# A change to a kernel

A Trainium2 kernel in raw Bass. Each change is traced through the code before it is run; then its result is given, and at the end why.

## The inputs

The reference program's inputs, by name, type and shape:

~~~text
x: float32 [2, 512, 128]
ctx_1024: float32 [2, 77, 128]
g_xattn: float32 [4]
g_ffn: float32 [4]
L0_xattn_Wq: float32 [128, 128]
L0_xattn_Wk: float32 [128, 128]
L0_xattn_Wv: float32 [128, 128]
L0_xattn_Wp: float32 [128, 128]
L0_xattn_focusing_factor: float32 []
L0_ffn_norm_weight: float32 [128]
L0_ffn_router_weight: float32 [16, 128]
L0_ffn_router_bias: float32 [16]
L0_ffn_fc1_weight: float32 [16, 512, 128]
L0_ffn_fc1_bias: float32 [16, 512]
L0_ffn_fc2_weight: float32 [16, 128, 512]
L0_ffn_fc2_bias: float32 [16, 128]
L1_xattn_Wq: float32 [128, 128]
L1_xattn_Wk: float32 [128, 128]
L1_xattn_Wv: float32 [128, 128]
L1_xattn_Wo: float32 [128, 128]
L1_xattn_pre_g: float32 [128]
L1_xattn_pre_b: float32 [128]
L1_xattn_ln_g: float32 [128]
L1_xattn_ln_b: float32 [128]
L1_ffn_Wq: float32 [128, 128]
L1_ffn_bq: float32 [128]
L1_ffn_Wk: float32 [128, 128]
L1_ffn_bk: float32 [128]
L1_ffn_Wv: float32 [128, 128]
L1_ffn_bv: float32 [128]
L1_ffn_Wo: float32 [128, 128]
L1_ffn_bo: float32 [128]
L1_ffn_Wg: float32 [128, 8]
L1_ffn_bg: float32 [8]
L1_ffn_W1: float32 [8, 128, 512]
L1_ffn_b1: float32 [8, 512]
L1_ffn_W2: float32 [8, 512, 128]
L1_ffn_b2: float32 [8, 128]
L1_ffn_g1: float32 [128]
L1_ffn_be1: float32 [128]
L1_ffn_g2: float32 [128]
L1_ffn_be2: float32 [128]
L2_xattn_W_q: float32 [128, 128]
L2_xattn_W_k: float32 [128, 128]
L2_xattn_W_v: float32 [128, 128]
L2_xattn_W_o: float32 [128, 128]
L2_xattn_b_o: float32 [128]
L2_ffn_router_w: float32 [128, 9]
L2_ffn_router_b: float32 [9]
L2_ffn_w1: float32 [8, 128, 512]
L2_ffn_w2: float32 [8, 512, 128]
L3_xattn_ln_gamma: float32 [128]
L3_xattn_ln_beta: float32 [128]
L3_xattn_w_q: float32 [128, 1024]
L3_xattn_w_kv: float32 [128, 2048]
L3_xattn_w_out: float32 [1024, 128]
L3_xattn_b_out: float32 [128]
L3_xattn_gate: float32 [1]
L3_ffn_w_router: float32 [128, 8]
L3_ffn_w1: float32 [8, 128, 512]
L3_ffn_b1: float32 [8, 512]
L3_ffn_w2: float32 [8, 512, 128]
L3_ffn_b2: float32 [8, 128]
~~~

## The kernel

This version passes the check below. Parts that the changes do not touch are left out, as marked.

~~~python
from contextlib import ExitStack
import numpy as np
import concourse.bass as bass
from concourse import mybir
F32 = mybir.dt.float32
BF16 = mybir.dt.bfloat16
U32 = mybir.dt.uint32
ALU = mybir.AluOpType
ACT = mybir.ActivationFunctionType
AX = mybir.AxisListType
P = 128
D = 128
B = 2
N = 512
T = B * N
NT = T // P
HT = NT // B
C = 77
F = 512
FC = F // P
SLOTS = 64
E0 = 16
E = 8
PAIRS = E0 // 2
KEEP = 5
EPS = 1e-5
RING = 6
# ... lines 28 to 35 left out
LATER = BLOCKS - E
ROWS = BLOCKS * P + N
NEG = -3.0e38
W_PARTS = [("ctxT", B * C), ("L0_WqT", D), ("L0_WkT", D), ("L0_WvT", D), ("L0_WpT", D), ("L0_routerT", E0),
           ("L1x_Wq", D), ("L1x_Wk", D), ("L1x_Wv", D), ("L1x_Wo", D),
           ("L1f_Wq", D), ("L1f_WqR", D), ("L1f_Wk", D), ("L1f_WkR", D), ("L1f_Wv", D), ("L1f_Wo", D),
# ... lines 42 to 53 stand in the diff
    for name, n in parts:
        out[name] = (at, n)
        at += n
    return out, at
W_AT, W_COLS = columns(W_PARTS)
W_FIRST = W_AT["L1x_Wq"][0]
R_AT, R_COLS = columns(R_PARTS)
C_AT, C_COLS = columns(C_PARTS)
C_FIRST = C_AT["cos"][0]
def shape_constants():
    c = np.zeros((P, C_COLS), np.float32)
    def put(name, a):
        at, n = C_AT[name]
        c[0:a.shape[0], at:at + n] = a
    p = np.arange(P)
    put("ident", np.eye(P))
    put("mask16", p[:, None] // 8 == np.arange(16)[None])
    put("mask8", p[:, None] // 16 == np.arange(8)[None])
    put("mask2", p[:, None] // 64 == np.arange(2)[None])
    put("blocks", p[:, None] // 8 == p[None] // 8)
    put("order8", np.tile(7 - np.arange(8), (P, 1)))
    put("order9", np.tile(8 - np.arange(9), (P, 1)))
    inv = 1.0 / 10000.0 ** (np.arange(0, 8, 2, dtype=np.float32) / np.float32(8))
    freqs = np.arange(N, dtype=np.float32)[:, None] * inv.astype(np.float32)[None]
    emb = np.concatenate([freqs, freqs], -1).astype(np.float32)
# ... lines 79 to 85 stand in the diff
            sel[2 * pair + m // SLOTS, pair, m] = 1
    put("pairsel", sel.reshape(E0, PAIRS * P))
    def halves(m):
# ... lines 89 to 94 stand in the diff
    put("later", np.tile(np.arange(LATER), (P, 1)))
    put("fills", np.tile(P * (1 + np.arange(3)), (P, 1)))
    put("spare", BLOCKS * P + P * np.arange(HT)[None] + p[:, None])
    return c
def build(nc, wpack, rpack, cpack, ones_in, ctx_rows, x_in, up0, up, b_l0, b2_l1, b2_l3, scratch, rows, out):
    with ExitStack() as ctx:
# ... lines 101 to 103 left out
        def sem(name):
            if name not in sems:
                sems[name] = ctx.enter_context(nc.semaphore(name))
            return sems[name]
# ... lines 108 to 111 left out
        B0 = sb("B0", [E0, D + 1])
        B2 = sb("B2", [E, 2, D])
        RINGW = sb("RINGW", [P, RING, UPW])
        X = sb("X", [P, NT, D])
        XH = sb("XH", [P, NT, D])
        HTR = sb("HTR", [P, T])
        Y = sb("Y", [P, NT, D])
        YT = sb("YT", [P, T])
        ACC = sb("ACC", [P, NT, D])
# ... lines 121 to 125 left out
        REC = sb("REC", [P, 4, 8])
# ... lines 127 to 131 left out
        GM = sb("GM", [P, NT, 16])
        GR = sb("GR", [P, NT, 16])
        GC = sb("GC", [P, NT, 16])
        GS = sb("GS", [P, NT, 16])
# ... lines 136 to 138 left out
        TMP = sb("TMP", [P, N])
        TMP2 = sb("TMP2", [P, N])
# ... lines 141 to 144 left out
        SM = sb("SM", [P, 64])
        BIG = sb("BIG", [P, 22528])
        PS = ctx.enter_context(nc.psum_tensor("PS", [P, 8, 512], F32))
        def w(name, a=0, b=None):
            at, n = W_AT[name]
            return Wt[:, at + a:at + (n if b is None else b)]
        def r(name, rows=P):
            at, n = R_AT[name]
            return Rt[0:rows, at:at + n]
        def c(name, rows=P):
            at, n = C_AT[name]
            return Ct[0:rows, at:at + n]
        ident = c("ident")
        big_at = [0]
        def big(rows, cols, dt=F32):
# ... lines 160 to 166 left out
        FW = B * D + B * N
        FALL = [big(P, FW) for _ in range(2)]
        FPARTS = ((C, 0, B * D), (P, B * D, B * D + N), (P, B * D + N, FW))
        FT = [[a[0:rows, lo:hi] for a in FALL] for rows, lo, hi in FPARTS]
# ... lines 171 to 181 left out
        S0 = big(P, NT * T, BF16).rearrange("p (t s) -> p t s", t=NT)
        S0T = big(P, PAIRS * T, BF16).rearrange("p (q t) -> p q t", q=PAIRS)
        XP = big(P, NT * 3 * D, BF16).rearrange("p (t i d) -> p t i d", t=NT, i=3)
        WP = big(P, NT * 48, BF16).rearrange("p (t i e) -> p t i e", t=NT, i=3)
        XET = YT
        GSL = big(P, PAIRS)
        HST = [XH[:, n * HT:n * HT + HT, :] for n in range(B)]
        YP = big(P, PAIRS * 3 * D, BF16).rearrange("p (q i d) -> p q i d", q=PAIRS, i=3)
# ... lines 190 to 209 left out
        CROSS = {1: cross_buffers(16592, 0, 1, 8, 1), 2: cross_buffers(FC * N * 2, 0, 2, 16, 1),
                 3: cross_buffers(FC * N * 2, 0, 3, 16, 8)}
# ... lines 212 to 214 left out
        VS = big(P, NT * 16 * 32).rearrange("p (t h d) -> p t h d", t=NT, h=16)
        flat_acc = ACC[:, :, :].rearrange("p t d -> p (t d)")
        PIE = [RINGW[:, j, 0:512].bitcast(BF16) for j in range(6)]
        PR = [a[:, n * N:(n + 1) * N] for a in (YT[:, :], flat_acc) for n in (0, 1)] + [big(P, N) for _ in range(4)]
# ... lines 219 to 224 stand in the diff
            big_at[0] = at
            return big(rows, cols)
        big_at[0] = 1024
        XT = [big(P, FC * P) for _ in range(2)]
# ... lines 229 to 233 left out
        YG = {kb: big_from(at, P, HT * 2 * D).rearrange("p (t i d) -> p t i d", t=HT, i=2) for kb, at in YG_AT.items()}
# ... lines 235 to 238 left out
        class Route:
            def __init__(self, b):
                a = RG[:, 256 * b:256 * b + 256]
                self.gate = [a[:, 0:4], a[:, 4:8]]
# ... lines 243 to 258 left out
        FS = sb("FS", [P, 3, 12])
        MPB = sb("MPB", [P, HT, 3, 4], BF16)
        def bc(ap, n, axis):
            a = ap.unsqueeze(axis)
            shape = list(a.shape)
            shape[axis] = n
            return a.to_broadcast(shape)
        def half(b):
            return slice(HT * b, HT * b + HT)
        def cols(b):
            return slice(N * b, N * b + N)
# ... lines 270 to 318 left out
            def do(self, ins):
                ins.then_inc(self.s, 1)
                self.n += 1
                self.eng.wait_ge(self.s, self.n)
            def settle(self, name):
                self.told[name] = self.told.get(name, 0) + 1
                self.eng.wait_ge(sem(name), self.told[name])
# ... lines 326 to 335 left out
        def _(sp):
# ... lines 337 to 346 left out
            def load_experts(lo, hi):
                for n in range(lo, hi):
                    if n >= RING:
                        sp.wait_ge(sem("expert_used"), n - RING + 1)
                    sp.dma_start(RINGW[:, n % RING, :], up0[n] if n < E0 else up[n - E0]).then_inc(sem(f"expert_loaded{n % RING}"), 16)
# ... lines 352 to 355 left out
            def spill(b, which):
                blocks = scratch[which].rearrange("(i j p) t -> i j p t", i=3, j=3)
                for n in range(3):
# ... lines 359 to 362 left out
                    sp.dma_start(to[:, :, cols(b)].rearrange("r p t -> p r t"), src).then_inc(sem(f"spilled{b}_{which}"), 16)
            def stack(b, which, heads, signal):
                rows = scratch[which].rearrange("(r h) t -> r h t", h=16)
                for lo, hi in ((0, 64), (64, 72)):
                    sp.dma_start((QS, KS)[which][lo:hi, heads, cols(b)], rows[lo:hi, heads, cols(b)]).then_inc(sem(signal), 16)
            first, rest, every = slice(0, 4), slice(4, 16), slice(0, 16)
            sp.wait_ge(sem("scattered"), 2)
# ... lines 370 to 380 left out
            for g in range(8):
                sp.wait_ge(sem("max_rows"), g + 1)
                b, h0 = g // 4, 4 * (g % 4)
                sp.dma_start(QS[72:75, h0:h0 + 4, cols(b)], MT[g % 2]).then_inc(sem(f"max_stacked{g % 2}"), 16)
# ... lines 385 to 388 left out
            def load_block(n):
# ... lines 390 to 399 left out
                else:
                    sp.wait_ge(sem("expert_used"), E0)
# ... lines 402 to 429 left out
            for b in range(B):
                sp.wait_ge(sem("x_final"), b + 1)
                sp.dma_start(out[:, half(b), :], X[:, half(b), :]).then_inc(sem("stored"), 16)
            sp.wait_ge(sem("stored"), 16 * B)
        @block.gpsimd
        def _(pool):
# ... lines 436 to 462 left out
            pool.wait_ge(sem("xn_ready"), 2)
# ... lines 464 to 489 left out
            def cross_units(k, heads):
# ... lines 491 to 493 left out
                for u in range(NT * heads // 8):
# ... lines 495 to 502 left out
                    nc.gpsimd.tensor_tensor(s, s, bc(REC[:, u % 4, :], C, 2), ALU.mult).then_inc(sem("x_p_normed"), 1)
# ... lines 504 to 511 left out
            def dispatch(k, b, t):
                for i in range(2):
                    at = bass.IndirectOffsetOnAxis(ap=ROUTE[b].slot_int[:, i, t:t + 1], axis=0)
                    nc.gpsimd.indirect_dma_start(rows[b], at, XH[:, HT * b + t, :], None).then_inc(sem(f"dispatched{b}"), 16)
# ... lines 516 to 594 left out
        def _(act):
            st = Steps(act, sem("act_step"))
            inputs_ready(act)
            nc.scalar.activation(IDB[:, :], ident, ACT.Copy).then_inc(sem("idb_ready"), 1)
# ... lines 599 to 601 left out
            def transposed(b, dst, scale=None, bias=None, bank=None):
                turns[0] += 1
                act.wait_ge(sem("tp_done"), turns[0])
                src = PS[:, 6 + b if bank is None else bank, :]
                if scale is None:
                    ins = nc.scalar.activation(dst[:, cols(b)], src, ACT.Copy)
                else:
                    ins = nc.scalar.activation(dst[:, cols(b)], src, ACT.Identity, bias=bias, scale=scale)
                ins.then_inc(sem("tr_ready"), 1)
# ... lines 611 to 632 left out
            def cross_vw(k, n, units):
# ... lines 634 to 637 left out
                nc.scalar.activation(x["vw"][:, b, u, 3:5, :], PS[:, 7, 0:2 * D].rearrange("p (i d) -> p i d", i=2),
                                     ACT.Copy).then_inc(sem("x_vw_ready"), 1)
            def cross_tiles(k, heads, chunks, scale, turn_in):
                x = CROSS[k]
                units = NT * heads // 8
                def q_out(b):
                    act.wait_ge(sem("x_q_done"), b + 1)
                    nc.scalar.activation(x["qc"][:, b, :], PS[:, 6 * b, :], ACT.Copy, scale=scale).then_inc(sem("x_q_ready"), 1)
# ... lines 646 to 653 left out
                for s in range(units + 3):
                    if s < units:
# ... lines 656 to 660 left out
                        for h in range(4, 8):
                            e = a[:, h * C:(h + 1) * C]
                            raw = e if k == 1 else PS[:, 2 * (s % 2) + 1, (h - 4) * C:(h - 3) * C]
                            ins = nc.scalar.activation(e, raw, ACT.Exp, bias=NTOP[:, s % 2, h:h + 1],
                                                       accum_out=REC[:, s % 4, h:h + 1])
                        ins.then_inc(sem("x_s_exp"), 1)
                    if s >= 3:
# ... lines 668 to 670 left out
                        for n, (lo, hi) in enumerate(((0, 3), (3, 5))):
                            act.wait_ge(sem("x_p_turned"), 2 * UNITS0[k] + 2 * u + n + 1)
                            nc.scalar.activation(x["pt"][u % 3][:, lo * P:hi * P], PS[:, 4 + n, 0:(hi - lo) * P], ACT.Copy)\
# ... lines 674 to 682 left out
                    if k > 1 and s == HALF_STEP + 1:
                        transposed(0, HTR)
                    if k > 1 and s == ROUTE_AT:
                        half_exp(k, 0)
            def half_exp(k, b):
                act.wait_ge(sem("router_shifted"), 1 + route(k, b) + 1)
                n = routed(k)
                nc.scalar.activation(GM[:, half(b), 0:n], GL[:, half(b), 0:n], ACT.Exp).then_inc(sem("router_exp"), 1)
# ... lines 691 to 697 stand in the diff
                for g in range(groups):
# ... lines 699 to 707 stand in the diff
            for b in range(B):
                transposed(b, QT)
            for b in range(B):
# ... lines 711 to 717 stand in the diff
            def router_exp(k, n):
                act.wait_ge(sem("router_shifted"), k + 1)
                nc.scalar.activation(GM[:, :, 0:n], GL[:, :, 0:n], ACT.Exp).then_inc(sem("router_exp"), 1)
            act.wait_ge(sem("ctx_turned"), 1)
            nc.scalar.activation(CTXN[:, :], PS[:, 5, 0:B * C], ACT.Identity, bias=w("pre_b"), scale=w("pre_g"))\
                .then_inc(sem("ctxn_ready"), 1)
            router_exp(0, E0)
# ... lines 725 to 731 stand in the diff
                    .then_inc(sem("slots_turned_ready"), 1)
            for q in range(PAIRS):
                act.wait_ge(sem("l0_hidden"), q + 1)
                if q >= 2:
                    act.wait_ge(sem("expert_used"), 2 * q - 2)
                for j in range(2):
                    for ch in range(FC):
                        at = ch * P + j * SLOTS
                        bias = RINGW[:, (2 * q + j) % RING, 2 * F + ch:2 * F + ch + 1]
                        ins = nc.scalar.activation(HST[q % 2][:, ch, j * SLOTS:(j + 1) * SLOTS],
                                                   PS[:, q % 2, at:at + SLOTS], ACT.Gelu, bias=bias)
# ... lines 743 to 747 left out
            slots_out(PAIRS - 1)
            def blocks(k, func):
                base = ALL * (k - 1)
                def rows_out(g):
                    act.wait_ge(sem("rows_turned"), 8 * (k - 1) + g + 1)
                    w = len(group_of(g)) * P
                    nc.scalar.activation(XT[g % 2][:, 0:w], PS[:, 0, 0:w], ACT.Copy).then_inc(sem("rows_turned_ready"), 1)
# ... lines 755 to 758 left out
                for n in range(ALL):
# ... lines 760 to 762 left out
                    else:
                        for ch in range(FC):
                            ins = nc.scalar.activation(HBLK[n % 2][:, ch, :], PS[:, 1 + n % 2, ch * P:(ch + 1) * P], func,
                                                       bias=RINGW[:, ring_slot(base + n), 2 * F + ch:2 * F + ch + 1])
# ... lines 767 to 774 left out
                    if k in GATED and n - 1 in COMB_AT:
                        b = COMB_AT.index(n - 1)
                        act.wait_ge(sem("comb_turned"), GATED[k] + b + 1)
                        nc.scalar.activation(COMBT[0:E, cols(b)], PS[0:E, 5, :], ACT.Copy).then_inc(sem("combt_ready"), 1)
# ... lines 779 to 785 left out
            for b in range(B):
                transposed(b, YT)
                act.wait_ge(sem("l1_wo"), b + 1)
                nc.scalar.activation(ACC[:, half(b), :], tiles(b), ACT.Gelu).then_inc(sem("l1_wo_gelu"), 1)
            for b in range(B):
                transposed(b, HTR)
                if b == 0:
                    for b2 in range(B):
                        clear = VS[:, half(b2), :, :].rearrange("p t h d -> p t (h d)")
                        nc.scalar.activation(clear, bc(c("cos"), HT, 1), ACT.Copy, scale=0.0).then_inc(sem("v_cleared"), 1)
                    for n in range(6):
                        act.wait_ge(sem("parted"), n + 1)
                        nc.scalar.activation(PIE[n][:, cols(0)], high(PARTS[n // 3][n % 3]), ACT.Copy).then_inc(sem("packed"), 1)
            def max_rows(g):
# ... lines 800 to 802 left out
                nc.scalar.activation(MT[g % 2], PS[0:12, 7, 0:256].bitcast(BF16), ACT.Copy).then_inc(sem("max_rows"), 1)
            def heads_copy(g):
# ... lines 805 to 807 left out
                nc.scalar.activation(OT[:, :], PS[:, 6, :], ACT.Copy).then_inc(sem("heads_copied"), 1)
# ... lines 809 to 835 left out
        def _(dve):
# ... lines 837 to 841 left out
            def ln_stats(b, src, shift=False):
# ... lines 843 to 849 left out
                if shift:
                    st.do(ins)
                    ins = v.tensor_scalar(LESS[:, half(b)], MV[:, half(b), 0], -1.0, None, ALU.mult)
                ins.then_inc(sem("ln_var"), 1)
                st.settle("ln_var")
            def ln_apply(b, src, earlier=0):
                dve.wait_ge(sem("ln_rstd"), norms[0] - earlier)
                for t in range(HT * b, HT * b + HT):
                    ins = v.tensor_scalar(XH[:, t, :], src[:, t, :], MV[:, t, 0:1], RS[:, t, 0:1],
                                          ALU.subtract, ALU.mult)
                return ins
            def ln(b, src):
                ln_stats(b, src)
                return ln_apply(b, src)
# ... lines 864 to 870 stand in the diff
                added = st.mark(v.tensor_copy(R, bc(order, groups, 2)))
# ... lines 872 to 877 stand in the diff
                            st.until(taken)
                        compared[s] = st.mark(v.tensor_tensor(G[:, 0:n - s, :], vt[:, 0:n - s, :], vt[:, s:n, :], ALU.is_ge))
                    if s > 1:
                        d, G = s - 1, (even, odd)[(s - 1) % 2]
                        st.until(max(compared[d], added))
                        added = st.mark(v.tensor_tensor(R[:, d:n, :], R[:, d:n, :], G[:, 0:n - d, :], ALU.add))
                        st.until(taken)
                        taken = st.mark(v.tensor_tensor(S[:, 0:n - d, :], S[:, 0:n - d, :], G[:, 0:n - d, :], ALU.subtract))
                st.until(taken)
                st.do(v.tensor_tensor(R, R, S, ALU.add))
# ... lines 888 to 893 left out
            def add_to_x(b, src, gate):
                st.do(v.scalar_tensor_tensor(out=X[:, half(b), :], in0=src, scalar=TG[:, gate:gate + 1],
                                             in1=X[:, half(b), :], op0=ALU.mult, op1=ALU.add))
            for b in range(B):
                ln_stats(b, X)
            for b in range(B):
                ln_apply(b, X, B - 1 - b).then_inc(sem("xh_ready"), 1)
                st.settle("xh_ready")
            inputs_ready(dve)
            for b in range(B):
                st.do(v.bn_stats(ST6[0:C, b, :], CX[:, b, :]))
                ins = v.bn_aggr(SM[0:C, 32 + 2 * b:34 + 2 * b], ST6[0:C, b, :])
# ... lines 906 to 908 left out
            for b in range(B):
                ins = v.tensor_scalar(CTXH[:, b, :], CX[:, b, :], SM[0:C, 32 + 2 * b:33 + 2 * b],
                                      SM[0:C, 40 + b:41 + b], ALU.subtract, ALU.mult)
            ins.then_inc(sem("ctx_normed"), 1)
# ... lines 913 to 945 stand in the diff
            dve.wait_ge(sem("l0_kv"), 1)
            for b in range(B):
                st.do(v.tensor_copy(VA[:, b, 0:D], PS[0:C, 1, b * D:(b + 1) * D]))
                st.do(v.memset(VA[:, b, D:D + 1], 1.0))
            focus_abs(0, PS[0:C, 0, 0:B * D].rearrange("p (b d) -> p b d", b=B), C, B)
            for b in range(B):
                dve.wait_ge(sem("l0_q"), b + 1)
                focus_abs(1 + b, tiles(4 + b), P, HT)
# ... lines 954 to 963 stand in the diff
                keep(1 + b, QF[:, half(b), :]).then_inc(sem("qf_ready"), 1)
                st.settle("qf_ready")
            for b in range(B):
                dve.wait_ge(sem("l0_sums"), b + 1)
                st.do(v.scalar_tensor_tensor(out=KVM[:, b, 0:D], in0=PS[:, 2 + b, 0:D], scalar=1.0 / N,
                                             in1=c("blocks"), op0=ALU.mult, op1=ALU.mult))
                st.do(v.tensor_scalar(SM[:, 24:25], PS[:, 2 + b, D:D + 1], 1.0 / C, None, ALU.mult))
                v.tensor_scalar(KVM[:, b, D:D + 16], c("mask16"), SM[:, 24:25], None, ALU.mult)\
                    .then_inc(sem("l0_state_ready"), 1)
                st.settle("l0_state_ready")
            for b in range(B):
# ... lines 975 to 979 left out
                v.tensor_tensor(Y[:, half(b), :].rearrange("p t (h i) -> p t h i", i=8),
                                y[:, :, 0:D].rearrange("p t (h i) -> p t h i", i=8), bc(z, 8, 3), ALU.mult)\
                    .then_inc(sem("y_ready"), 1)
                st.settle("y_ready")
            dve.wait_ge(sem("tg_ready"), 1)
            for b in range(B):
                dve.wait_ge(sem("l0_o"), b + 1)
# ... lines 987 to 995 stand in the diff
                if bias is None:
                    st.do(v.tensor_copy(gl, src))
                else:
                    st.do(v.tensor_tensor(gl, src, bc(bias, NT, 1), ALU.add))
                st.do(v.tensor_reduce(G1[:, :], gl, AX.X, ALU.max))
                v.tensor_tensor(gl, gl, bc(G1[:, :], n, 2), ALU.subtract).then_inc(sem("router_shifted"), 1)
                st.settle("router_shifted")
                dve.wait_ge(sem("router_exp"), k + 1)
                st.do(v.tensor_reduce(G1[:, :], GM[:, :, 0:n], AX.X, ALU.add))
                st.do(v.reciprocal(G1[:, :], G1[:, :]))
                st.do(v.tensor_tensor(GR[:, :, 0:n], GM[:, :, 0:n], bc(G1[:, :], n, 2), ALU.mult))
# ... lines 1007 to 1010 left out
            for n in range(SLOTS // 8):
# ... lines 1012 to 1014 left out
            st.do(v.tensor_tensor(LW, LW, LG, ALU.not_equal))
            st.do(v.tensor_tensor_scan(CUM, ONESR, LW, 0.0, ALU.mult, ALU.add))
            v.tensor_tensor(CUM, CUM, LW, ALU.mult).then_inc(sem("places_ready"), 1)
# ... lines 1018 to 1031 stand in the diff
            st.do(v.tensor_tensor(GS[:, :, :], GS[:, :, :], bc(G2[:, :], E0, 2), ALU.mult))
            split3([WP[:, :, i, :] for i in range(3)], GS[:, :, :], GM[:, :, :]).then_inc(sem("shares_ready"), 1)
            st.settle("shares_ready")
            dve.wait_ge(sem("shares_gathered"), 1)
            both = TMP[:, 0:6 * PAIRS].rearrange("p (q i j) -> p q i j", q=PAIRS, j=2)
            own = c("mask2").unsqueeze(1).unsqueeze(1).to_broadcast([P, PAIRS, 3, 2])
            gathered = PS[:, 7, 0:6 * PAIRS].rearrange("p (q i j) -> p q i j", q=PAIRS, j=2)
            st.do(v.tensor_tensor(both, gathered, own, ALU.mult))
            st.do(v.tensor_reduce(GSL[:, :], both.rearrange("p q i j -> p q (i j)"), AX.X, ALU.add))
            for q in range(PAIRS):
                dve.wait_ge(sem("expert_used"), 2 * q + 2)
                st.do(v.tensor_scalar(TMP[:, 0:D], PS[:, 3 - q % 2, 0:D], GSL[:, q:q + 1], None, ALU.mult))
                split3([YP[:, q, i, :] for i in range(3)], TMP[:, 0:D], TMP2[:, 0:D]).then_inc(sem("yp_ready"), 1)
                st.settle("yp_ready")
            def next_apply(b):
                ln_apply(b, X).then_inc(sem("xh_ready"), 1)
                st.settle("xh_ready")
            def level0_out(b):
                dve.wait_ge(sem("scattered"), b + 1)
# ... lines 1051 to 1054 left out
            def attended_bias(k, b):
                bias = r({2: "L2_bo", 3: "b_out"}[k])
                st.do(v.tensor_tensor(X[:, half(b), :], X[:, half(b), :], bc(bias, HT, 1), ALU.add))
            def cross_tiles(k, heads, tail, before):
# ... lines 1059 to 1061 left out
                for s in range(units + 6):
# ... lines 1063 to 1069 left out
                    if s < units:
# ... lines 1071 to 1080 left out
                        v.tensor_tensor(a[:, 0], raw[:, 0], bc(ntop[:, 0], C, 2), ALU.add).then_inc(sem("x_s_shifted"), 1)
                        st.settle("x_s_shifted")
                    if 1 <= s <= units:
# ... lines 1084 to 1091 left out
                        if k > 1 and u < OWN_NORMS:
                            dve.wait_ge(sem("x_sum_ready"), UNITS0[k] + u + 1)
                            v.tensor_tensor(a, a, bc(REC[:, u % 4, :], C, 2), ALU.mult).then_inc(sem("x_p_normed"), 1)
# ... lines 1095 to 1100 left out
                    if k == 1 and s == units + 4:
                        gain(0, "ln_g", "ln_b").then_inc(sem("xh_ready"), 1)
# ... lines 1103 to 1119 left out
            def route_shift(k, b):
# ... lines 1121 to 1128 left out
                v.tensor_tensor(gl, src, bc(top, n, 2), ALU.subtract).then_inc(sem("router_shifted"), 1)
                st.settle("router_shifted")
            def route_picks(k, b):
                ro, n = ROUTE[b], routed(k)
                gc, gm, gr = (a[:, half(b), 0:n] for a in (GC, GM, GR))
                order = c(f"order{n}")
# ... lines 1135 to 1151 left out
            def route_gates(k, b):
                ro, n = ROUTE[b], routed(k)
                gc, gm, scale = GC[:, half(b), 0:n], GM[:, half(b), 0:n], G2[:, half(b)]
# ... lines 1155 to 1161 left out
                if k in GATED:
                    st.do(v.tensor_tensor(gc, gm, ro.both, ALU.mult))
                    v.tensor_tensor(gc, gc, bc(scale, n, 2), ALU.mult).then_inc(sem("gates_dense"), 1)
# ... lines 1165 to 1189 left out
            def combine(k, b):
                ro = ROUTE[b]
                dve.wait_ge(sem(f"returned{b}"), 16 * 2 * HT * k)
                for i in range(2):
                    for t in range(HT):
                        to, y, gate = ACC[:, HT * b + t, :], YG[k, b][:, t, i, :], ro.gate[i][:, t:t + 1]
# ... lines 1196 to 1243 left out
            gain(1, "ln_g", "ln_b").then_inc(sem("xh_ready"), 1)
            st.settle("xh_ready")
            ln_stats(0, X)
            ln_apply(0, X).then_inc(sem("xh_ready"), 1)
# ... lines 1248 to 1251 left out
            for b in range(B):
                dve.wait_ge(sem("qk_done"), 2 * b + 1)
                for which in range(2):
# ... lines 1255 to 1257 left out
                    st.do(v.scalar_tensor_tensor(out=TMP[:, :], in0=PS[:, n, :], scalar=w(names[0]), in1=c("cos"),
                                                 op0=ALU.add, op1=ALU.mult))
                    st.do(v.scalar_tensor_tensor(out=TMP2[:, :], in0=PS[:, n + 1, :], scalar=w(names[1]), in1=c("sin"),
                                                 op0=ALU.add, op1=ALU.mult))
                    if b:
                        v.tensor_tensor(TURNED[which], TMP[:, :], TMP2[:, :], ALU.add).then_inc(sem("late_turned"), 1)
# ... lines 1264 to 1266 left out
                    v.tensor_tensor(parts[0], TMP[:, :], TMP2[:, :], ALU.add).then_inc(sem("parted"), 1)
# ... lines 1268 to 1271 left out
                if b == 0:
                    ln_apply(1, X).then_inc(sem("xh_ready"), 1)
# ... lines 1274 to 1277 left out
                v.tensor_tensor(VS[:, half(b), :, 0:8], PS[:, 4 + b, :].rearrange("p (t h i) -> p t h i", t=HT, i=8),
                                bc(r("bv"), HT, 1).rearrange("p t (h i) -> p t h i", i=8), ALU.add).then_inc(sem("v_ready"), 1)
# ... lines 1280 to 1288 left out
            def heads_out(g):
# ... lines 1290 to 1294 left out
                v.tensor_tensor(Y[:, half(b), 32 * g4:32 * g4 + 32].rearrange("p t (j i) -> p t j i", i=8),
                                o[:, :, :, 0:8], bc(rec, 8, 3), ALU.mult).then_inc(sem("heads_ready"), 1)
# ... lines 1297 to 1366 left out
            def finish(b):
                combine(3, b)
                v.scalar_tensor_tensor(out=X[:, half(b), :], in0=ACC[:, half(b), :], scalar=TG[:, 7:8],
                                       in1=X[:, half(b), :], op0=ALU.mult, op1=ALU.add).then_inc(sem("x_final"), 1)
# ... lines 1371 to 1374 left out
        def _(pe):
            mm, tp = nc.tensor.matmul, nc.tensor.transpose
            inputs_ready(pe)
            turns = {}
            def turn(m, b, src, ready, value, bank=None):
# ... lines 1380 to 1437 left out
            def cross_tiles(k, heads, chunks, wq, tm, norms):
# ... lines 1439 to 1441 left out
                def query(b):
                    mm(PS[:, 6 * b, :], wq, HTR[:, cols(b)], start=True, stop=True).then_inc(sem("x_q_done"), 1)
# ... lines 1444 to 1609 left out
            ins.then_inc(sem("l0_kv"), 1)
            for b in range(B):
                turn(0, b, XH, "xh_ready", b + 1)
            for b in range(B):
# ... lines 1614 to 1616 left out
                ins.then_inc(sem("l0_q"), 1)
            pe.wait_ge(sem("l0_k_ready"), 1)
            for b in range(B):
                mm(PS[:, 2 + b, 0:D + 1], KF[:, b, :], VA[:, b, 0:D + 1], start=True, stop=True).then_inc(sem("l0_sums"), 1)
# ... lines 1621 to 1639 left out
            for b in range(B):
                turned(3, b)
                mm(PS[0:E0, b, :], w("L0_routerT"), HTR[:, cols(b)], start=True, stop=True).then_inc(sem("l0_logits"), 1)
# ... lines 1643 to 1657 left out
            for t in range(NT):
                pe.wait_ge(sem("slots_ready"), t + 1)
# ... lines 1660 to 1666 left out
            pe.wait_ge(sem("gathered_ready"), 2)
# ... lines 1668 to 1682 left out
            def second0(q):
                y = 3 - q % 2
                pe.wait_ge(sem("l0_hidden_ready"), q + 1)
                if q >= 2:
                    pe.wait_ge(sem("yp_ready"), q - 1)
# ... lines 1688 to 1695 left out
            def gather_shares():
                pe.wait_ge(sem("shares_ready"), 1)
                pe.wait_ge(sem("x_kv_raw"), 1)
                for q in range(PAIRS):
                    for t in range(NT):
                        ins = mm(PS[:, 7, 6 * q:6 * q + 6], S0[:, t, q * P:(q + 1) * P], WP[:, t, :, 2 * q:2 * q + 2],
# ... lines 1702 to 1704 left out
            for q in range(PAIRS):
                if q + 1 < PAIRS:
                    if q >= 1:
                        pe.wait_ge(sem("l0_hidden_ready"), q)
                    hidden0(q + 1)
                slots_turn(q)
                second0(q)
                if q == 1:
# ... lines 1713 to 1727 stand in the diff
                turned(5, b)
                for j in range(HT):
                    ins = mm(PS[:, b, j * D:(j + 1) * D], tile_of(YT, b, j), w("L1x_Wo"), start=True, stop=True)
                ins.then_inc(sem("l1_wo"), 1)
            def keep_busy(bank, n):
                for _ in range(n):
                    mm(PS[:, bank, 0:N // 2], ident, c("cos")[:, 0:N // 2], start=True, stop=True)
            for b in range(B):
                turn(6, b, XH, "xh_ready", 6 + b + 1)
                turned(6, b)
                for which, names in enumerate((("L1f_Wq", "L1f_WqR"), ("L1f_Wk", "L1f_WkR"))):
                    if b and which:
                        pe.wait_ge(sem("parted"), 3)
                    for n, name in enumerate(names):
                        ins = mm(PS[:, QK_BANKS[b][which] + n, :], w(name), HTR[:, cols(b)], start=True, stop=True)
# ... lines 1743 to 1853 left out
def kernel(**inputs):
    import concourse.bacc as bacc
    from concourse.bass_utils import run_bass_kernel_spmd as run
    a = {n: np.asarray(x) for n, x in inputs.items()}
    turn = np.array([8 * (i // 8) + (i % 8 + 4) % 8 for i in range(D)])
    order = np.array([8 * (i % 16) + i // 16 for i in range(D)])
    def chunked(m):
        return m.reshape(-1, P, m.shape[1]).transpose(1, 0, 2).reshape(P, -1)
    def col(vec):
        return vec.reshape(-1, 1)
    parts = {
# ... lines 1865 to 1867 left out
        "L1f_Wq": a["L1_ffn_Wq"][:, order], "L1f_WqR": a["L1_ffn_Wq"][:, turn[order]], "L1f_Wk": a["L1_ffn_Wk"][:, order],
        "L1f_WkR": a["L1_ffn_Wk"][:, turn[order]], "L1f_Wv": a["L1_ffn_Wv"], "L1f_Wo": a["L1_ffn_Wo"], "L1f_Wg": a["L1_ffn_Wg"],
        "L2x_WqT": a["L2_xattn_W_q"].T, "L2x_Wk": a["L2_xattn_W_k"], "L2x_Wv": a["L2_xattn_W_v"], "L2x_Wo": a["L2_xattn_W_o"],
        "L2f_router": a["L2_ffn_router_w"],
        "L3x_wqT": chunked(a["L3_xattn_w_q"].T), "L3x_wk": a["L3_xattn_w_kv"][:, :1024], "L3x_wv": a["L3_xattn_w_kv"][:, 1024:],
# ... lines 1873 to 1885 stand in the diff
    }
    def experts(w1, w2, b1):
        n = w1.shape[0]
        second = w2.reshape(n, FC, P, D).transpose(0, 2, 1, 3).reshape(n, P, FC * D)
        return np.concatenate([w1, second, b1.reshape(n, FC, P).transpose(0, 2, 1)], 2)
    arrays = {
        "wpack": np.concatenate([parts[n] for n, _ in W_PARTS], 1),
        "rpack": np.concatenate([rows[n] for n, _ in R_PARTS])[None],
        "cpack": shape_constants(),
        "ones": np.full((3, 16 * T // 2), 0x3F803F80, np.uint32).view(np.float32),
# ... lines 1896 to 1899 left out
        "up": np.concatenate([experts(a["L1_ffn_W1"], a["L1_ffn_W2"], a["L1_ffn_b1"]),
                              experts(a["L2_ffn_w1"], a["L2_ffn_w2"], np.zeros((E, F), np.float32)),
# ... lines 1902 to 1910 left out
    rows = [nc.dram_tensor(f"rows{b}", (ROWS, D), F32).ap() for b in range(B)]
# ... lines 1912 to 1915 left out
~~~

## The check

Each version is built for the chip and then run in the instruction-level simulator with its race detector on. The run must end, and the outputs must be finite and agree with the reference within bounds. A version can fail by a data race, a semaphore race, a deadlock, NaN or inf, wrong values, a read of memory that it has not written, or a refusal by the build. The simulator fills memory that was never written with NaN and refuses most reads of bytes that still belong to an earlier tile.

## Change 1, to the kernel above

~~~diff
--- before.py
+++ after.py
@@ -42,12 +42,12 @@
            ("L1f_Wg", E), ("L2x_WqT", D), ("L2x_Wk", D), ("L2x_Wv", D), ("L2x_Wo", D), ("L2f_router", E + 1),
            ("L3x_wqT", 1024), ("L3x_wk", 1024), ("L3x_wv", 1024), ("L3x_wout", 1024), ("L3f_router", E),
            ("pre_g", 1), ("pre_b", 1), ("L3_gamma", 1), ("L3_beta", 1),
-           ("bq", 1), ("bqR", 1), ("bk", 1), ("bkR", 1)]
-R_PARTS = [("g_xattn", 4), ("g_ffn", 4), ("gate", 1), ("focus", 1), ("norm_weight", D), ("ln_g", D), ("ln_b", D),
+           ("norm_col", 1), ("bq", 1), ("bqR", 1), ("bk", 1), ("bkR", 1)]
+R_PARTS = [("g_xattn", 4), ("g_ffn", 4), ("gate", 1), ("focus", 1), ("ln_g", D), ("ln_b", D),
            ("bv", D), ("bo", D), ("g1", D), ("be1", D), ("g2", D), ("be2", D), ("bg", E),
            ("L2_bo", D), ("L2_router_b", E + 1), ("b_out", D)]
 C_PARTS = [("ident", P), ("mask16", 16), ("mask8", 8), ("mask2", 2), ("blocks", D), ("order8", 8), ("order9", 9),
-           ("cos", N), ("sin", N), ("iota", SLOTS), ("pairsel", PAIRS * P),
+           ("cos", N), ("sin", N), ("iota", SLOTS // 2), ("pairsel", PAIRS * P),
            ("tri", P // 2), ("ones16", P // 2), ("base8", E), ("over8", E), ("later", 7), ("spare", HT), ("fills", 3)]
 def columns(parts):
     at, out = 0, {}
@@ -79,7 +79,6 @@
     sign = np.where(np.arange(8) < 4, -1.0, 1.0)
     put("cos", np.repeat(np.cos(emb).T, 16, 0))
     put("sin", np.repeat((np.sin(emb) * sign).T, 16, 0))
-    put("iota", np.tile(1 + np.arange(SLOTS), (P, 1)))
     sel = np.zeros((E0, PAIRS, P))
     for pair in range(PAIRS):
         for m in range(P):
@@ -89,6 +88,8 @@
         bits = np.where(m, 0x3F80, 0).astype(np.uint16)
         return np.ascontiguousarray(bits).view(np.float32)
     put("tri", halves(p[:, None] < p[None]))
+    slots = np.tile(1 + np.arange(SLOTS, dtype=np.float32), (P, 1)).view(np.uint32) >> 16
+    put("iota", np.ascontiguousarray(slots.astype(np.uint16)).view(np.float32))
     put("ones16", halves(np.ones((P, P), bool)))
     put("base8", np.tile(P * np.arange(E), (P, 1)))
     put("over8", np.tile(P * (E - 1) - P * np.arange(E), (P, 1)))
@@ -219,6 +220,7 @@
         TURNED = [RG[:, :], RK[:, :]]
         flat_y = Y[:, :, :].rearrange("p t d -> p (t d)")
         PARTS = [[RG[:, :], flat_y[:, 0:N], flat_y[:, N:2 * N]], [RK[:, :], YT[:, 0:N], YT[:, N:2 * N]]]
+        JUNK = [TMP[:, :], flat_y[:, 0:N], flat_y[:, N:2 * N]]
         def high(a):
             return a.bitcast(BF16).rearrange("p (n i) -> p n i", i=2)[:, :, 1]
         def big_from(at, rows, cols):
@@ -691,7 +693,8 @@
             def focus_ln(fi, rows, groups):
                 t1, t2 = FT[fi]
                 act.wait_ge(sem("focus_abs"), fi + 1)
-                nc.scalar.activation(t1, t2, ACT.Ln, bias=SM[0:rows, 63:64]).then_inc(sem("focus_ln"), 1)
+                st.do(nc.scalar.activation(t1, t2, ACT.Ln, bias=SM[0:rows, 63:64]))
+                nc.scalar.activation(t1, t1, ACT.Identity, scale=r("focus", rows)).then_inc(sem("focus_ln"), 1)
             def focus_exp(fi, rows, groups):
                 t1, t2 = FT[fi]
                 act.wait_ge(sem("focus_max"), fi + 1)
@@ -699,9 +702,26 @@
                     ins = nc.scalar.activation(t2[:, g * D:(g + 1) * D], t1[:, g * D:(g + 1) * D], ACT.Exp,
                                                bias=FS[0:rows, fi, 4 + g:5 + g], accum_out=FS[0:rows, fi, 8 + g:9 + g])
                 ins.then_inc(sem("focus_exp"), 1)
+            def focus_sum(fi, rows, groups):
+                t1, t2 = FT[fi]
+                for g in range(groups):
+                    ins = nc.scalar.activation(JUNK[fi][0:rows, g * D:(g + 1) * D], t2[:, g * D:(g + 1) * D], ACT.Copy,
+                                               accum_out=FS[0:rows, fi, g:g + 1])
+                ins.then_inc(sem("focus_sum"), 1)
+            def focus_scaled(fi, rows, groups):
+                t1, t2 = FT[fi]
+                act.wait_ge(sem("focus_scale"), fi + 1)
+                for g in range(groups):
+                    ins = nc.scalar.activation(t1[:, g * D:(g + 1) * D], t2[:, g * D:(g + 1) * D], ACT.Copy, scale=FS[0:rows, fi, g:g + 1])
+                ins.then_inc(sem("focus_scaled"), 1)
             for b in range(B):
                 transposed(b, HTR)
-            for f in (focus_ln, focus_exp):
+            act.wait_ge(sem("l0_kv"), 1)
+            nc.scalar.activation(FT[0][0], PS[0:C, 0, 0:B * D], ACT.Copy, scale=-0.01).then_inc(sem("focus_less"), 1)
+            for b in range(B):
+                act.wait_ge(sem("l0_q"), b + 1)
+                nc.scalar.activation(FT[1 + b][0], PS[:, 4 + b, :], ACT.Copy, scale=-0.01).then_inc(sem("focus_less"), 1)
+            for f in (focus_ln, focus_exp, focus_sum, focus_scaled):
                 f(0, C, B)
                 for b in range(B):
                     f(1 + b, P, HT)
@@ -711,7 +731,7 @@
                 transposed(b, YT)
             rest_ready(act)
             for b in range(B):
-                transposed(b, HTR)
+                transposed(b, HTR, w("norm_col"), 0.0)
                 act.wait_ge(sem("l0_logits"), b + 1)
                 nc.scalar.activation(LG[:, cols(b)], PS[0:E0, b, :], ACT.Identity, bias=B0[:, D:D + 1])\
                     .then_inc(sem("l0_logits_ready"), 1)
@@ -725,7 +745,7 @@
             cross_raw(1, 0, 1)
             for n in range(2):
                 act.wait_ge(sem("gathered"), n + 1)
-                nc.scalar.activation(XET[:, cols(n)], PS[:, 4 + n, :], ACT.Copy).then_inc(sem("gathered_ready"), 1)
+                nc.scalar.activation(XET[:, cols(n)], PS[:, 4 + n, :], ACT.Identity, scale=w("norm_col")).then_inc(sem("gathered_ready"), 1)
             def slots_out(q):
                 act.wait_ge(sem("slots_turned"), q + 1)
                 nc.scalar.activation(S0T[:, q, :], PS[:, 4 + q % 2, :].bitcast(BF16), ACT.Copy)\
@@ -864,7 +884,7 @@
             def gain(b, name, name2):
                 st.do(v.tensor_tensor(XH[:, half(b), :], XH[:, half(b), :], bc(r(name), HT, 1), ALU.mult))
                 return v.tensor_tensor(XH[:, half(b), :], XH[:, half(b), :], bc(r(name2), HT, 1), ALU.add)
-            def count_larger(val, n, order):
+            def count_larger(val, n, order, between=None):
                 R, S, even, odd = FR
                 groups = FW // n
                 vt = val.rearrange("p (g i) -> p i g", i=n)
@@ -872,6 +892,8 @@
                 taken = st.mark(v.memset(S, 0.0))
                 compared = {}
                 for s in range(1, n + 1):
+                    if s == n // 2 and between is not None:
+                        between()
                     if s < n:
                         G = (even, odd)[s % 2]
                         if s > 2:
@@ -913,33 +935,27 @@
             st.settle("ctx_normed")
             def focus_abs(fi, src, rows, groups):
                 t1, t2 = (a.rearrange("p (g d) -> p g d", g=groups) for a in FT[fi])
-                st.do(v.tensor_scalar(t1, src, -0.01, None, ALU.mult))
+                dve.wait_ge(sem("focus_less"), fi + 1)
                 v.tensor_tensor(t2, src, t1, ALU.max).then_inc(sem("focus_abs"), 1)
                 st.settle("focus_abs")
-                dve.wait_ge(sem("focus_abs"), fi + 1)
-                v.tensor_reduce(FS[0:rows, fi, 0:groups], t2, AX.X, ALU.add).then_inc(sem("focus_sum"), 1)
-                st.settle("focus_sum")
             def focus_max(fi, rows, groups):
                 t1 = FT[fi][0]
                 dve.wait_ge(sem("focus_ln"), fi + 1)
-                st.do(v.tensor_scalar(t1, t1, r("focus", rows), None, ALU.mult))
                 v.tensor_reduce(FS[0:rows, fi, 4:4 + groups], t1.rearrange("p (g d) -> p g d", g=groups), AX.X, ALU.max,
                                 negate=True).then_inc(sem("focus_max"), 1)
                 st.settle("focus_max")
             def focus_scale(fi, rows, groups):
-                t2 = FT[fi][1].rearrange("p (g d) -> p g d", g=groups)
                 fs = FS[0:rows, fi, :]
-                dve.wait_ge(sem("focus_exp"), fi + 1)
+                dve.wait_ge(sem("focus_sum"), fi + 1)
                 st.do(v.reciprocal(fs[:, 8:8 + groups], fs[:, 8:8 + groups]))
                 st.do(v.tensor_scalar(fs[:, 0:groups], fs[:, 0:groups], 1.0 / D, 1e-6, ALU.mult, ALU.add))
-                st.do(v.tensor_tensor(fs[:, 0:groups], fs[:, 0:groups], fs[:, 8:8 + groups], ALU.mult))
-                for g in range(groups):
-                    ins = v.tensor_scalar(t2[:, g, :], t2[:, g, :], fs[:, g:g + 1], None, ALU.mult)
-                st.do(ins)
+                v.tensor_tensor(fs[:, 0:groups], fs[:, 0:groups], fs[:, 8:8 + groups], ALU.mult).then_inc(sem("focus_scale"), 1)
+                st.settle("focus_scale")
             def keep(fi, dst):
                 rows, lo, hi = FPARTS[fi]
                 kept = FR[0][0:rows, :, lo // 8:hi // 8].rearrange("p i g -> p g i")
-                val = FT[fi][1].rearrange("p (g i) -> p g i", i=8)
+                val = FT[fi][0].rearrange("p (g i) -> p g i", i=8)
+                dve.wait_ge(sem("focus_scaled"), fi + 1)
                 return v.scalar_tensor_tensor(out=dst.rearrange("p a (h i) -> p (a h) i", i=8), in0=kept, scalar=KEEP - 0.5, in1=val,
                                               op0=ALU.is_lt, op1=ALU.mult)
             st.do(v.memset(FALL[1][:, 0:B * D], 0.0))
@@ -954,10 +970,12 @@
             focus_max(0, C, B)
             for b in range(B):
                 focus_max(1 + b, P, HT)
-            focus_scale(0, C, B)
-            for b in range(B):
-                focus_scale(1 + b, P, HT)
-            count_larger(FALL[1][:, :], 8, c("order8"))
+            dve.wait_ge(sem("focus_exp"), 1 + B)
+            def focus_scales():
+                focus_scale(0, C, B)
+                for b in range(B):
+                    focus_scale(1 + b, P, HT)
+            count_larger(FALL[1][:, :], 8, c("order8"), focus_scales)
             keep(0, KF[:, :, :]).then_inc(sem("l0_k_ready"), 1)
             st.settle("l0_k_ready")
             for b in range(B):
@@ -987,9 +1005,7 @@
                 add_to_x(b, tiles(4 + b), 0)
                 ln_stats(b, X)
             for b in range(B):
-                st.do(ln_apply(b, X, B - 1 - b))
-                v.tensor_tensor(XH[:, half(b), :], XH[:, half(b), :], bc(r("norm_weight"), HT, 1), ALU.mult)\
-                    .then_inc(sem("xn_ready"), 1)
+                ln_apply(b, X, B - 1 - b).then_inc(sem("xn_ready"), 1)
                 st.settle("xn_ready")
             def router(k, n, src, bias):
                 gl = GL[:, :, 0:n]
@@ -1018,14 +1034,15 @@
             st.settle("places_ready")
             dve.wait_ge(sem("places_turned"), 1)
             places = PS[:, 3, 0:NT * E0].rearrange("p (t e) -> p t e", t=NT)
-            st.do(v.tensor_copy(GC[:, :, :], places))
+            place = TMP2[:, 0:NT * E0 // 2].bitcast(BF16).rearrange("p (t e) -> p t e", t=NT)
+            st.do(v.tensor_copy(place, places))
             for t in range(NT):
-                v.tensor_tensor(S0[:, t, :].rearrange("p (e s) -> p e s", e=E0), bc(c("iota"), E0, 1),
-                                bc(GC[:, t, :], SLOTS, 2), ALU.is_equal).then_inc(sem("slots_ready"), 1)
+                v.tensor_tensor(S0[:, t, :].rearrange("p (e s) -> p e s", e=E0), bc(c("iota").bitcast(BF16), E0, 1),
+                                bc(place[:, t, :], SLOTS, 2), ALU.is_equal).then_inc(sem("slots_ready"), 1)
                 st.settle("slots_ready")
             dve.wait_ge(sem("l0_logits_turned"), 1)
             router(0, E0, PS[:, 2, 0:NT * E0].rearrange("p (t e) -> p t e", t=NT), None)
-            st.do(v.scalar_tensor_tensor(out=GS[:, :, :], in0=GC[:, :, :], scalar=0.0, in1=GR[:, :, :], op0=ALU.is_gt, op1=ALU.mult))
+            st.do(v.scalar_tensor_tensor(out=GS[:, :, :], in0=place, scalar=0.0, in1=GR[:, :, :], op0=ALU.is_gt, op1=ALU.mult))
             st.do(v.tensor_reduce(G2[:, :], GS[:, :, :], AX.X, ALU.add))
             st.do(v.tensor_scalar(G2[:, :], G2[:, :], 1e-37, None, ALU.max))
             st.do(v.reciprocal(G2[:, :], G2[:, :]))
@@ -1713,15 +1730,16 @@
                     gather_shares()
                 if 0 <= q - VALUES_AT < B:
                     cross_vw(1, q - VALUES_AT, 1, ident)
-            pe.wait_ge(sem("yp_ready"), PAIRS)
             pe.wait_ge(sem("slots_turned_ready"), PAIRS)
-            for t in range(NT):
+            for b in range(B):
                 for q in range(PAIRS):
-                    for i in range(3):
-                        ins = mm(PS[:, 4 + t // HT, (t % HT) * D:(t % HT + 1) * D], S0T[:, q, t * P:(t + 1) * P],
-                                 YP[:, q, i, :], start=(q == 0 and i == 0), stop=(q == PAIRS - 1 and i == 2))
-                if t % HT == HT - 1:
-                    ins.then_inc(sem("scattered"), 1)
+                    pe.wait_ge(sem("yp_ready"), q + 1)
+                    for j in range(HT):
+                        t = HT * b + j
+                        for i in range(3):
+                            ins = mm(PS[:, 4 + b, j * D:(j + 1) * D], S0T[:, q, t * P:(t + 1) * P], YP[:, q, i, :],
+                                     start=(q == 0 and i == 0), stop=(q == PAIRS - 1 and i == 2))
+                ins.then_inc(sem("scattered"), 1)
             cross_tiles(1, 8, 1, w("L1x_Wq"), 4, 2)
             for b in range(B):
                 turn(5, b, XH, "xh_ready", 4 + b + 1)
@@ -1873,13 +1891,13 @@
         "L3x_wout": chunked(a["L3_xattn_w_out"]), "L3f_router": a["L3_ffn_w_router"],
         "pre_g": col(a["L1_xattn_pre_g"]), "pre_b": col(a["L1_xattn_pre_b"]),
         "L3_gamma": col(a["L3_xattn_ln_gamma"]), "L3_beta": col(a["L3_xattn_ln_beta"]),
-        "bq": col(a["L1_ffn_bq"][order]), "bqR": col(a["L1_ffn_bq"][turn[order]]),
+        "norm_col": col(a["L0_ffn_norm_weight"]), "bq": col(a["L1_ffn_bq"][order]), "bqR": col(a["L1_ffn_bq"][turn[order]]),
         "bk": col(a["L1_ffn_bk"][order]), "bkR": col(a["L1_ffn_bk"][turn[order]]),
         "ctxT": a["ctx_1024"].reshape(B * C, D).T,
     }
     rows = {
         "g_xattn": a["g_xattn"], "g_ffn": a["g_ffn"], "gate": a["L3_xattn_gate"], "focus": a["L0_xattn_focusing_factor"].reshape(1),
-        "norm_weight": a["L0_ffn_norm_weight"], "ln_g": a["L1_xattn_ln_g"], "ln_b": a["L1_xattn_ln_b"],
+        "ln_g": a["L1_xattn_ln_g"], "ln_b": a["L1_xattn_ln_b"],
         "bv": a["L1_ffn_bv"], "bo": a["L1_ffn_bo"], "g1": a["L1_ffn_g1"], "be1": a["L1_ffn_be1"],
         "g2": a["L1_ffn_g2"], "be2": a["L1_ffn_be2"], "bg": a["L1_ffn_bg"], "L2_bo": a["L2_xattn_b_o"],
         "L2_router_b": a["L2_ffn_router_b"], "b_out": a["L3_xattn_b_out"],
~~~

### Trace

1. Hunks, in order.
   - W_PARTS gains "norm_col". R_PARTS loses "norm_weight". "iota" halves to 32 fp32 columns.
   - The iota table is rebuilt as packed bf16.
   - JUNK is added: TMP and the two halves of flat_y.
   - `focus_ln` gains a scaling activation. `focus_sum`, `focus_scaled` and three `focus_less` activations are added on ScalarE.
   - HTR and XET take the scale norm_col.
   - `count_larger` gains a callback.
   - On VectorE, `focus_abs`, `focus_max`, `focus_scale` and `keep` lose work. `focus_scales` runs inside the count.
   - The norm_weight multiply leaves VectorE.
   - `place` in TMP2 (bf16) replaces GC.
   - The scatter loop on TensorE is re-nested over banks 4 and 5.
   - The host packing follows the new names.

2. iota: 1..64 as float32, upper 16 bits kept, gives 64 uint16 per row, viewed as 32 floats. `put` needs n = SLOTS // 2 = 32, which matches. Every integer to 64 fits bf16's 8 significant bits, so `c("iota").bitcast(BF16)` is [128, 64] with exact values.

3. place: 8*16//2 = 64 columns of TMP2 give 128 bf16, shaped [P, 8, 16]. Writer: `st.do(v.tensor_copy(place, places))`. Last reader: the GS `scalar_tensor_tensor`. The next printed TMP2 write is the later `split3(..., TMP2[:, 0:D])` on VectorE, after `shares_ready` is settled. No printed line overwrites it in between.

4. norm_col: is it loaded before `transposed(b, HTR, w("norm_col"), 0.0)`? `rest_ready(act)` stands directly in front; its body is left out, but the name sits past W_FIRST like the other later weights. Weighting per feature after the transpose, with features on partitions, equals the removed multiply along D. XET gets the same scale after the gather, so the expert path is weighted once.

5. focus_less: can ScalarE and VectorE meet in one bank? ScalarE reads bank 0 after `l0_kv`, then banks 4 and 5 after `l0_q` 1 and 2. VectorE meanwhile copies VA from bank 1, and its read of bank 0, 4 or 5 stands behind `dve.wait_ge(sem("focus_less"), fi + 1)`. These values are 1, 2, 3, one per activation, so the reads of each bank are ordered. ScalarE issues `transposed(b, HTR)` twice first, and those need only `xh_ready` 1 and 2, raised by VectorE before its focus code. TensorE issues the `l0_kv` work before turn 0, so no cycle appears.

6. focus_ln: Ln writes t1, and the Identity activation reads t1 in place. `st.do` puts a completion wait between the two on the same engine. That is the discipline the kernel follows for a read of freshly written data on one engine.

7. The ScalarE loop is `for f in (focus_ln, focus_exp, focus_sum, focus_scaled)`, with the inner order fi = 0, 1, 2. The issue order is therefore exp(0), exp(1), exp(2), sum(0), sum(1), sum(2), scaled(0)...
   - exp(0) writes t2 columns 0:256 of rows 0:77, two activations, then increments `focus_exp`.
   - exp(1) and exp(2) wait on `focus_max` 2 and 3. VectorE raises those after `focus_ln`, so they say nothing of exp(0)'s completion.
   - sum(0) reads `t2[:, g * D:(g + 1) * D]`.

   Which wait orders that read behind exp(0)'s write? `focus_sum` holds no `act.wait_ge` and no `st.do`. `focus_exp` ends in `then_inc(sem("focus_exp"), 1)`, and only VectorE waits on it, with `dve.wait_ge(sem("focus_exp"), 1 + B)`. The last trip is tighter: exp(2)'s fourth activation and sum(2) on the same half have only sum(0) and sum(1) between them, and no wait either.

8. Does the strict FIFO of ScalarE close this? The Trainium skill's PSUM page calls the queue FIFO, which is issue order. Its VectorE page warns that a same-engine read-after-write is not safe without a semaphore, and measured a ScalarE accumulator output read stale by the next operation's `scale`. Step 6 shows this kernel inserting a wait for the same case. The read of t2 in `focus_sum` stays unordered: a data race on SBUF, on every schedule.

9. The order also changes the meaning. Before, the sum was over max(src, -0.01*src), taken in `focus_abs` before the exponential overwrote t2. Now it is over the exponentials, whose sum already sits in FS columns 8+. The scale becomes (S/D + 1e-6)/S, close to 1/128, in place of mean/S. For keys this weights the tokens differently, so values go wrong as well.

10. focus_scaled waits for `focus_scale` fi+1, raised by VectorE after `focus_sum` fi+1. It writes t1, which `keep` reads after `focus_scaled`. VectorE counts on FALL[1] while ScalarE only reads it, so this part holds. FR's placement is left out. JUNK's flat_y halves are rewritten by VectorE as Y only after all three `focus_sum` waits.

11. focus_scales at s = 4: VectorE waits for sums that need nothing further from the count, so no deadlock. The ordering of the values by size is unchanged by a positive scale.

12. Scatter: b = 0, bank 4.
    - q = 0, j = 0: i = 0 starts columns 0:128, and i = 1, 2 add.
    - j = 1, i = 0 carries start at columns 128:256. By the PSUM page, `first_mm` clears the written bits of the whole 2 KiB bank in its quadrants, columns 0:128 included. j = 2 and j = 3 do the same.
    - q = 1, j = 0, i = 0 finds clear bits and overwrites: pair 0's partial sum is lost for j = 0, 1, 2. Only j = 3 keeps it.

    The old nest finished each t before starting the next. Bank 5 has the same loss. This gives finite wrong values, without an error at the time.

13. The `yp_ready` waits run q+1 = 1..8 for b = 0 and are already met for b = 1. Only `scattered` reaches 1 and 2, as VectorE expects.

14. Ranking. The unordered t2 read in level 0 comes first in time and holds on every schedule, and the race detector sees it during the run. The wrong mean and the lost partial sums would show only in the comparison at the end. Forecast: a data race on t2 between `focus_exp` and `focus_sum` on ScalarE, with wrong values behind it should same-engine order be accepted.

Verdict before the run: it fails with a data race (chance of passing: 4 in 100).

### Result

The version failed with a data race.

~~~text
RaceCondition: Single-core race (core 0)
READ(BIG) without proper synchronization with prior op WRITE(BIG) which is Activation instruction #14, but this READ is only synchronized with Activation instructions through #13.
Prior Instruction I-1841 : ACT Activation wait:S[focus_max]>=1 out=[dt.float32@BIG_set+1536:[[22528, 77], [1, 128]], dt.float32@FS_set+8:[[36, 77], [1, 1]]] in=[dt.float32@BIG_set+256:[[22528, 77], [1, 128]], dt.float32@FS_set+4:[[36, 77], [1, 1]], 1, 0] func=ActivationFunctionType.Exp 
Current Instruction I-1853 : ACT Activation out=[dt.float32@TMP_set:[[512, 77], [1, 128]], dt.float32@FS_set:[[36, 77], [1, 1]]] in=[dt.float32@BIG_set+1536:[[22528, 77], [1, 128]], 0, 1, 0] func=ActivationFunctionType.Copy 
~~~

## Trying a fix

Steps 7 and 9 found it: I-1841, Activation #14, is `focus_exp(0)` writing t2 at BIG+1536; I-1853 is `focus_sum(0)` reading it, synchronized only through #13. The sums must precede the exponentials, with a wait between. Step 12's bank-wide restart also needs one start per bank.

~~~diff
--- before.py
+++ after.py
@@ -699,4 +699,5 @@
                 t1, t2 = FT[fi]
                 act.wait_ge(sem("focus_max"), fi + 1)
+                act.wait_ge(sem("focus_sum"), fi + 1)
                 for g in range(groups):
                     ins = nc.scalar.activation(t2[:, g * D:(g + 1) * D], t1[:, g * D:(g + 1) * D], ACT.Exp,
@@ -722,5 +723,5 @@
                 act.wait_ge(sem("l0_q"), b + 1)
                 nc.scalar.activation(FT[1 + b][0], PS[:, 4 + b, :], ACT.Copy, scale=-0.01).then_inc(sem("focus_less"), 1)
-            for f in (focus_ln, focus_exp, focus_sum, focus_scaled):
+            for f in (focus_ln, focus_sum, focus_exp, focus_scaled):
                 f(0, C, B)
                 for b in range(B):
@@ -1739,5 +1740,5 @@
                         for i in range(3):
                             ins = mm(PS[:, 4 + b, j * D:(j + 1) * D], S0T[:, q, t * P:(t + 1) * P], YP[:, q, i, :],
-                                     start=(q == 0 and i == 0), stop=(q == PAIRS - 1 and i == 2))
+                                     start=(q == 0 and j == 0 and i == 0), stop=(q == PAIRS - 1 and i == 2))
                 ins.then_inc(sem("scattered"), 1)
             cross_tiles(1, 8, 1, w("L1x_Wq"), 4, 2)
~~~

Each sum now reads t2 behind `focus_abs`, and `focus_exp` waits for that sum before overwriting it. `focus_scaled` stays behind the exponentials through VectorE's wait for three of them. One start clears each scatter bank, and the other columns first overwrite, then add. The sums need nothing from VectorE beyond `focus_abs`, so no cycle appears. The main risks are left-out aliases of FALL[0] or JUNK, and faults after the old stop. Chance of passing: 80 in 100.

The patched version stopped with an error in the simulator.

~~~text
RuntimeError: I-6454: start=False matmul into PS outside an open accumulation group in that PSUM bank (none started, already stopped, or the data belongs to another group): missing start=True?
~~~

### A second try, on top of the first

The run stops with no race on t2, so the first fault is gone; the scatter patch fell short. I-6454 is a `start=False` matmul into PS outside an open group. The patch gave each scatter bank one start, at q = 0, j = 0, i = 0, but four stops, one per j at q = 7, i = 2. So j = 1 began with no start of its own, and after j = 0's stop the later columns still had matmuls to come. The message does not say which of the two I-6454 is. The change's nest, with q outside j, interleaves four groups in one bank. A repair needs each column group started, completed and stopped before the next. Putting j outside q does that, and it keeps the change's progressive `yp_ready` waits.

~~~diff
--- before.py
+++ after.py
@@ -1734,11 +1734,11 @@
             pe.wait_ge(sem("slots_turned_ready"), PAIRS)
             for b in range(B):
-                for q in range(PAIRS):
-                    pe.wait_ge(sem("yp_ready"), q + 1)
-                    for j in range(HT):
-                        t = HT * b + j
+                for j in range(HT):
+                    t = HT * b + j
+                    for q in range(PAIRS):
+                        pe.wait_ge(sem("yp_ready"), q + 1)
                         for i in range(3):
                             ins = mm(PS[:, 4 + b, j * D:(j + 1) * D], S0T[:, q, t * P:(t + 1) * P], YP[:, q, i, :],
-                                     start=(q == 0 and j == 0 and i == 0), stop=(q == PAIRS - 1 and i == 2))
+                                     start=(q == 0 and i == 0), stop=(q == PAIRS - 1 and i == 2))
                 ins.then_inc(sem("scattered"), 1)
             cross_tiles(1, 8, 1, w("L1x_Wq"), 4, 2)
~~~

Each column now runs 24 matmuls, eight pairs by three parts, with one start and one stop, before the next start clears the bank's bits. Finished columns keep their data, since only bits are cleared. This is the passing kernel's order with the pair waits moved inward; repeated waits are already met. `scattered` still reaches 1 and 2. What remains is a fault later than I-6454 or a value error in the moved focus and norm work. Chance of passing: 87 in 100.

The patched version passed the check.

The run confirms that the patched version keeps order on t2 and gives values within bounds; it was not run on a chip. The patch cures the faults. With j outside q, only the first column's matmuls can precede the last `yp_ready`, so most of the re-nesting is given up. The first try's "needs one start per bank" is false: the patch that passed starts each bank four times, once for each column group, with the group before it finished. Two more readings are too strong. "A repair needs each column group started, completed and stopped" and "The sums must precede the exponentials": one start with one stop per bank, or a separate buffer, could serve as well.

## Why change 1 failed

On one engine other than TensorE, a read needs a wait that covers the write's completion, or an explicit drain. The VectorE page of the Trainium skill says likewise that program order does not make a same-engine read-after-write safe. Before the change, VectorE took the sum in `focus_abs`, behind a wait on the write of t2, and ScalarE wrote the exponentials only after `focus_max`, which VectorE raised later. The change reads t2 in `focus_sum` on ScalarE, with no wait on the exponentials that `focus_exp` wrote there.

The scatter has a second rule. By the PSUM page, a start clears the written bits of the whole bank in its quadrants, so a partial sum left open there is overwritten by its next matmul. For the matmuls of this kernel the simulator further refuses a `start=False` matmul outside an open group, which the first try, with one start but four stops for each bank, met although the page allows one start for a bank with disjoint columns. The original nest, with each tile finished before the next start, met both.

On a chip the race is unclear: nine activations lie between each write and its read, and the page measures stale reads only for close pairs.

The trace in hindsight. The forecast was right, for the right cause: step 7 decided it, with step 8 giving the rule. Two statements are false. Step 1 has "`keep` lose work": `keep` gains a wait and changes its source to `FT[fi][0]`. Step 7 has "The last trip is tighter": the first pair has 1+4+4 = 9 activations between, and the last 2+4+3 = 9.

The wrong mean of step 9 and the lost partial sums of step 12 were not run to a result in this version; both recount correctly. Step 12's "without an error at the time" and step 14's "would show only in the comparison at the end" are likely false for the partial sums in the simulator: its message in the first try shows that it checks accumulation groups, and the change's nest starts j = 1 while j = 0's group is still open in the same bank. The patched version has neither: t2 keeps what `focus_abs` wrote until `focus_sum` has read it, and each tile's sum is finished before the next start in its bank. Steps 3, 4, 5 and 10 rested partly on left-out lines.

To carry over. When a reduction moves to the engine that also overwrites its input, check that a wait orders its read behind the last write there, and that the buffer still holds the value the sum was meant for. When a matmul loop is re-nested, check that no start falls inside another open sum in the same bank and quadrants.
